# A change to a kernel

A Trainium2 kernel in raw Bass. Each change is traced through the code before it is run; then its result is given, and at the end why.

## The inputs

From the reference program:

~~~python
kernel_name = 'mk_perceiver_d1_seqx_r2_0c1513'
~~~

The reference program's inputs, by name, type and shape:

~~~text
x: float32 [16, 64, 512]
ctx_1024: float32 [16, 512, 512]
L0_xattn_Wq: float32 [512, 512]
L0_xattn_bq: float32 [512]
L0_xattn_Wk: float32 [512, 512]
L0_xattn_bk: float32 [512]
L0_xattn_Wv: float32 [512, 512]
L0_xattn_bv: float32 [512]
L0_xattn_Wo: float32 [512, 512]
L0_xattn_bo: float32 [512]
L0_attn_Wqkvg: float32 [2048, 512]
L0_attn_bqkvg: float32 [2048]
L0_attn_wave_frequency: float32 [16]
L0_attn_wave_damping: float32 [16]
L0_attn_wave_phase: float32 [16]
L0_attn_field_coupling: float32 [16, 16]
L0_attn_Wout: float32 [512, 512]
L0_attn_bout: float32 [512]
L0_ffn_W1: float32 [2048, 512]
L0_ffn_b1: float32 [2048]
L0_ffn_W2: float32 [512, 2048]
L0_ffn_b2: float32 [512]
~~~

## The kernel

This version passes the check below. Parts that the changes do not touch are left out, as marked.

~~~python
from contextlib import ExitStack
from concourse import bass, mybir
F32 = mybir.dt.float32
F32R = mybir.dt.float32r
I8 = mybir.dt.int8
ALU = mybir.AluOpType
ACT = mybir.ActivationFunctionType
AX = mybir.AxisListType
P = 128
B, T, D = 16, 64, 512
S = 512
SC = S // P
# ... lines 13 to 18 left out
NT = B * T // P
DC = D // P
FC = FF // P
# ... lines 22 to 33 left out
def perceiver_kernel(nc, x, ctx, wq, wk, wv, woT, bo, wgT, bg, freq, damp, phase, coup, woutT, bout, w1T, w2T, b2,
                     small, out):
    st = ExitStack()
    with st:
# ... lines 38 to 60 left out
        def f(ap):
            return ap.bitcast(F32)
# ... lines 63 to 73 left out
        mix_hi = sb("mix_hi", [P, P], F32R)
        mix_lo = sb("mix_lo", [P, P], F32R)
        ident = sb("ident", [P, P])
        ones = sb("ones", [P, 1])
# ... lines 78 to 86 left out
        b1c = sb("b1c", [P, FC])
        bqg = sb("bqg", [P, 2, DC])
# ... lines 89 to 97 left out
        wabs = sb("wabs", [P, 8])
        winv = sb("winv", [P, 4])
# ... lines 100 to 126 left out
        ((wvo_hi, wvo_lo, s_t, work, prob, at, amsb, amt_hi, amt_lo, wab_late),
# ... lines 128 to 130 left out
         (wab, turns, sum_k, sum_q, bias_x, sum_p)) = region(
# ... lines 132 to 141 left out
            [("wab", [P, 3, FF], F32), ("turns", [P, H, CT], F32), ("sum_k", [P, D], F32), ("sum_q", [P, D], F32),
             ("bias_x", [P, D], F32), ("sum_p", [P, D // 2], F32)])
        bank = [st.enter_context(nc.psum_tensor(f"bank{n}", [P, 512], F32)) for n in range(8)]
        small_in, bo_in, wo_in, wv_in = map(sem, ("small_in", "bo_in", "wo_in", "wv_in"))
        wst_in = [sem(f"wst_in{n}") for n in range(3)]
        wab_in = [sem(f"wab_in{n}") for n in range(3)]
# ... lines 148 to 154 left out
        consts, par_in, tpos_ok = sem("consts"), sem("par_in"), sem("tpos_ok")
# ... lines 156 to 159 left out
        sums_ok, sumq_ok, qbias_ps, qbias_ok, u_ps, ctok_sum, ctok_ok, xbias_ps, xbias_ok, xres_ok = map(sem, (
            "sums_ok", "sumq_ok", "qbias_ps", "qbias_ok", "u_ps", "ctok_sum", "ctok_ok", "xbias_ps", "xbias_ok",
            "xres_ok"))
        abs_ok, abssum_ps, scale_ok, scaled_ok, tern_ok, lag_turned, late_in = map(sem, (
            "abs_ok", "abssum_ps", "scale_ok", "scaled_ok", "tern_ok", "lag_turned", "late_in"))
# ... lines 165 to 171 left out
        prob_turned, at_ok, am_ps, am_ok, amt_ps, amt_hi_ok, amt_lo_ok, att_ps, x1_ok = map(sem, (
            "prob_turned", "at_ok", "am_ps", "am_ok", "amt_ps", "amt_hi_ok", "amt_lo_ok",
            "att_ps", "x1_ok"))
# ... lines 175 to 215 left out
        def w_chunk(k):
            q = k % 4
            return rows(w1T)[:, q, :] if k < 4 else rows(w2T)[:, 4 * q:4 * q + 4, :]
        def w_place(k, at):
            return at if k < 4 else at.rearrange("p (c n) -> p c n", c=4)
# ... lines 221 to 229 left out
            return 4 + t if t < 4 else t - 2
        def first_xn(t):
            return xn6[:, t, :] if t < NT - 2 else xn[:, t - NT + 2, :]
        lags = nc.dram_tensor("lags", (2, H, 2 * T), F32, kind="Internal").ap()
        def wvo_bank(d):
            return bank[(4, 5, 6, 4)[d]]
        def ctx_bank(j):
            return bank[(0, 1, 3, 5)[j]]
        def wst_tile(k):
            return wst2[:, k % 3, :] if k % 3 < 2 else wst[:, 3, :]
        block = st.enter_context(nc.Block())
        @block.sync
        def _(sp):
            def first_loads(o):
                sp.dma_start(wqraw[:, o, :], rows(wq)[:, o, :]).then_inc(wqk_in[o], 16)
                sp.dma_start(wkraw[:, o, :], rows(wk)[:, o, :]).then_inc(wqk_in[o], 16)
                if o == 0:
                    sp.dma_start(cols[:, :, :], small[0]).then_inc(small_in, 16)
                    for n, a in enumerate((freq, damp, phase)):
                        sp.dma_start(wpar[:, n, :], a.partition_broadcast(P)).then_inc(par_in, 16)
# ... lines 250 to 258 stand in the diff
                first_loads(o)
            for k in range(3):
                abs_load(k)
            sp.dma_start(woraw[:, :, :], rows(woT)).then_inc(wo_in, 16)
            sp.dma_start(bias_x[:, :], bo.partition_broadcast(P)).then_inc(bo_in, 16)
            def raw_load(i):
                both = ctx[2 * i:2 * i + 2].rearrange("b (m j) e -> j (b m) e", j=BLK)
                for g in (0, 2, 1, 3):
                    sp.dma_start(raw_pair(i)[BLK * g:BLK * g + BLK, :, :],
                                 both[:, :, 2 * BLK * g:2 * BLK * g + 2 * BLK]).then_inc(raw_in[i % 2], 16)
            def ctx_load(b):
                sp.dma_start(ctx_tile(b), rows(ctx[b])).then_inc(ctx_in[b % 6], 16)
            ctx_load(0)
# ... lines 272 to 284 stand in the diff
                if i == 2:
                    sp.wait_ge(ctok_ok, 1)
                    sp.wait_ge(mix_ok, 1)
                    sp.wait_ge(norm_ok, 1)
                else:
# ... lines 290 to 295 stand in the diff
                    for m, part in enumerate((lag_hi, lag_lo)):
                        sp.dma_start(lags[m, :, T:2 * T], lag_none[0:H, :]).then_inc(lag_put, 16)
                        sp.dma_start(lags[m, :, 0:T], f(part[0:H, :])).then_inc(lag_put, 16)
            for n in range(4):
                if n == 0:
                    sp.wait_ge(block_ok, DC * (NT - 1))
                elif n == 1:
                    sp.wait_ge(am_ps, NT - 2)
                elif n == 3:
                    sp.wait_ge(block_ok, DC * NT)
                sp.dma_start(wg_tile(n), rows(wgT[n])).then_inc(wg_in[n], 16)
            sp.wait_ge(abs_ok, 2 * DC)
            sp.dma_start(bkb[:, :], bg[0].partition_broadcast(P)).then_inc(kvb_in, 16)
            sp.dma_start(bvb[:, :], bg[1].partition_broadcast(P)).then_inc(kvb_in, 16)
            sp.dma_start(bias_o[:, :], bout.partition_broadcast(P)).then_inc(bout_in, 16)
            for k in range(2 * DC):
                if k < 3:
                    sp.wait_ge(wg_lo_ok[k + 1], DC)
                else:
                    sp.wait_ge(tern_ok, k - 2)
                ternary_load(k)
            sp.wait_ge(v_ps, NT)
            sp.wait_ge(lag_put, 64)
            for m, part in enumerate((toe_hi, toe_lo)):
                shifted = bass.AP(tensor=lags.tensor, offset=m * H * 2 * T, ap=[[1, T], [2 * T, H], [1, T]])
                for q in range(2):
                    sp.dma_start(f(part[q * T:q * T + T, :, (1 - q) * T:(1 - q) * T + T]),
                                 shifted).then_inc(toe_in, 16)
            sp.wait_ge(tern_ok, 2 * DC)
            sp.dma_start(woutraw[:, :, :], rows(woutT)).then_inc(wout_in, 16)
            sp.wait_ge(conv_ps, H)
            sp.dma_start(bias_2[:, :], b2.partition_broadcast(P)).then_inc(b2_in, 16)
            for t in range(NT):
                sp.wait_ge(final_ok, t + 1)
                sp.dma_start(out_v[:, t, :], resid[:, t, :]).then_inc(stored, 16)
            sp.wait_ge(stored, 16 * NT)
        @block.gpsimd
        def _(pool):
            steps = [0]
            def link(ins):
# ... lines 336 to 348 stand in the diff
            pool.wait_ge(tpos_ok, 2)
            pool.iota(tpos[:, NC:CT], pattern=[[1, 1]], base=T - 1, channel_multiplier=-1,
                      allow_small_or_imprecise_dtypes=True).then_inc(tpos_ok, 1)
            def bc(row):
                return row.unsqueeze(2).to_broadcast([P, H, CT])
            pool.wait_ge(tpos_ok, 3)
            pool.tensor_scalar(tpos[:, :], tpos[:, :], 0.0, None, ALU.max).then_inc(tpos_ok, 1)
            pool.wait_ge(tpos_ok, 4)
            pool.wait_ge(par_in, 64)
            link(pool.tensor_tensor(targ[:, :, :], bc(wpar[:, 0, :]), tpos[:, :].unsqueeze(1).to_broadcast([P, H, CT]),
                                    ALU.mult))
            pool.tensor_tensor(targ[:, :, :], targ[:, :, :], bc(wpar[:, 2, :]), ALU.add).then_inc(tpos_ok, 1)
            def rstd(n):
                pool.wait_ge(ln_var, n + 1)
                pool.tensor_tensor(ln_rs[:, n:n + 1], ln_ve[:, n:n + 1], neg_half[:, :], ALU.pow).then_inc(ln_rstd, 1)
                pool.wait_ge(ln_rstd, 2 * n + 1)
                pool.tensor_scalar(ln_nb[:, n:n + 1], ln_mv[:, n, 0:1], ln_rs[:, n:n + 1], -1.0, ALU.mult,
                                   ALU.mult).then_inc(ln_rstd, 1)
            for t in range(NT):
                rstd(t)
            def attn_bias(t):
                pool.wait_ge(xbias_ok, 1)
# ... lines 371 to 414 left out
        def _(act):
# ... lines 416 to 430 left out
                act.activation(in_blocks(m1_hi[:, e, 0:D // 2]), blocks_first(bank[e][:, 0:D // 2]),
                               ACT.Copy).then_inc(m1_hi_ok, 1)
                act.activation(m1_hi[:, e, D // 2:D], bank[e][:, D // 2:D], ACT.Copy).then_inc(m1_hi_ok, 1)
            def wvo_hi_part(d):
                act.wait_ge(wvo_ps, d + 1)
                act.activation(wvo_hi[:, d, :], wvo_bank(d)[:, :], ACT.Copy).then_inc(wvo_hi_ok, 1)
            def first_tiles(ts):
                for t in ts:
                    ln_apply(t, t, first_xn(t))
            def first_xt(ts):
                for t in ts:
                    xt_part(t, t, turn_bank(t))
            def q_part(n):
                d, h = q_piece(n)
                act.wait_ge(q_ps, n + 1)
                act.activation(qT[:, d, half(h)], q_bank(n)[:, :], ACT.Identity, bias=qbias[:, d:d + 1],
                               scale=1.0).then_inc(q_ok, 1)
            first_tiles((0, 1, 2, 3, 4, 5))
            first_xt((0, 1, 2, 3))
            first_tiles((6, 7))
# ... lines 451 to 458 stand in the diff
            first_xt((6, 7))
            act.wait_ge(qbias_ok, 1)
            q_part(0)
            abs_part(1)
            q_part(1)
            abs_part(2)
            act.wait_ge(sumq_ok, DC)
            q_part(2)
            q_part(3)
# ... lines 468 to 474 stand in the diff
            q_part(6)
            q_part(7)
            def split_hi(n, hi, a, b):
                act.wait_ge(wg_in[n], 16)
                act.activation(hi[:, a:b, :], wg_tile(n)[:, a:b, :], ACT.Copy).then_inc(wg_hi_ok[n], b - a)
            def mt_part(i, j):
                act.wait_ge(ctx_turned, DC * i + j + 1)
                if i or j >= 2:
                    act.wait_ge(scored, DC * i + 2 * (j // 2) - 1)
                act.activation(mt[:, j % 2, :], ctx_bank(j)[:, :], ACT.Copy).then_inc(mt_ok, 1)
            def scores_part(p):
                act.wait_ge(scored, DC * (p + 1))
                if p:
                    act.wait_ge(exp_ok, p)
                    act.wait_ge(topk, 8 * p - 6)
                else:
                    act.wait_ge(ctok_ok, 1)
                act.activation(s_t[:, :], bank[2][:, :], ACT.Identity, bias=ctok[:, p:p + 1],
                               scale=1.0).then_inc(scores_ok, 1)
            def keep_exp(p):
# ... lines 495 to 497 left out
                act.activation(prob[:, :], s_t[:, :], ACT.Exp, bias=nmax[:, :], scale=SCALE).then_inc(exp_ok, 1)
            def at_part(p):
                act.wait_ge(prob_turned, p + 1)
                if p:
                    act.wait_ge(am_ps, p)
                act.activation(at[:, :, :, :], bank[4][:, :].rearrange("p (c b n) -> p b c n", c=SC, b=2),
                               ACT.Copy).then_inc(at_ok, 1)
            def am_part(p):
                act.wait_ge(am_ps, p + 1)
                if p:
                    act.wait_ge(amt_ps, p)
                act.activation(amsb[:, :], bank[5][:, :], ACT.Copy).then_inc(am_ok, 1)
            def amt_hi_part(p):
                act.wait_ge(amt_ps, p + 1)
                if p:
                    act.wait_ge(att_ps, p)
                act.activation(amt_hi[:, :], bank[7][:, :], ACT.Copy).then_inc(amt_hi_ok, 1)
            def ln2_apply(t):
                if t == 7:
                    act.wait_ge(xres_ok, NT)
                elif t:
# ... lines 519 to 534 stand in the diff
                if i >= 2:
                    am_part(i - 2)
                mt_part(i, 0)
                mt_part(i, 1)
                if i >= 2:
                    amt_hi_part(i - 2)
                if i >= 3:
# ... lines 542 to 551 stand in the diff
                if i == NT - 1:
                    split_hi(0, wk_hi, 0, DC)
                if i >= 1:
                    at_part(i - 1)
                if i >= 2:
                    ln2_apply(i - 2)
                scores_part(i)
# ... lines 559 to 568 stand in the diff
            amt_hi_part(6)
            split_hi(1, wv_hi, DC // 2, DC)
            at_part(7)
            act.wait_ge(scored, DC * NT)
            split_hi(2, wgq_hi, 0, DC)
            split_hi(3, wgg_hi, 0, DC)
            am_part(7)
            amt_hi_part(7)
            ln2_apply(6)
            xt_part(NT + 6, 6, ln2_bank(6))
            ln2_apply(7)
            def scale_part(k):
                act.wait_ge(scale_ok, 1)
                act.wait_ge(wst_in[k % 3], 16 * (k // 3 + 1))
                v = wst_tile(k)
                act.activation(v, v, ACT.Copy, scale=winv[:, 2 + k // 4:3 + k // 4]).then_inc(scaled_ok, 1)
            for t in range(NT):
                act.wait_ge(kb_ok, t + 1)
                if t >= 2:
                    act.wait_ge(dep_lo_ok, t - 1)
                if t < 2:
# ... lines 590 to 600 left out
            act.wait_ge(small_in, 48)
            for n in range(2 * DC):
# ... lines 603 to 606 left out
                act.activation(qfT[:, c, tokens], bank[4 + n % 4][:, :], ACT.Relu, bias=bqg[:, 0, c:c + 1],
# ... lines 608 to 612 left out
                act.activation(xn[:, n % 2, :], bank[4 + n % 4][:, :], ACT.Exp, bias=bqg[:, 0, c:c + 1],
# ... lines 614 to 624 left out
            for n in range(2 * DC + 1):
                if n < 2 * DC:
# ... lines 627 to 630 left out
                    act.activation(gate[:, n % 2, :], bank[6 + n % 2][:, :], ACT.Sigmoid, bias=bqg[:, 1, c:c + 1],
# ... lines 632 to 646 left out
                if n == 2 * DC - 1:
                    act.wait_ge(rinv_ok, NT)
                    act.activation(rsum[:, :], ones[:, :], ACT.Gelu)
# ... lines 650 to 655 left out
            for n in range(2 * FC):
# ... lines 657 to 661 left out
                act.activation(g32[:, n % 2, :], bank[n % 2][:, :], ACT.Gelu, bias=b1c[:, n % FC:n % FC + 1],
# ... lines 663 to 666 left out
        def _(dve):
            steps = [0]
            def link(ins):
                steps[0] += 1
                ins.then_inc(dve_step, 1)
                dve.wait_ge(dve_step, steps[0])
            def bc(row, n):
                return row.unsqueeze(2).to_broadcast([P, H, n])
# ... lines 675 to 712 left out
            dve.wait_ge(small_in, 16)
            link(dve.tensor_tensor(bqk[:, :], cols[:, 0, :], cols[:, 1, :], ALU.mult))
            link(dve.tensor_reduce(bqk1[:, :], bqk[:, :], AX.X, ALU.add))
            dve.wait_ge(par_in, 64)
            dve.tensor_reduce(nmax[0:H, :], cpl[0:H, :], AX.X, ALU.max, negate=True).then_inc(cmax_ok, 1)
# ... lines 718 to 725 left out
            dve.tensor_copy(qbias[:, :], bank[4][:, 0:DC + 1]).then_inc(qbias_ok, 1)
# ... lines 727 to 732 left out
            link(dve.tensor_scalar(z, u, 2.0, None, ALU.add))
            link(dve.reciprocal(z2, z))
            link(dve.tensor_tensor(z, u, z2, ALU.mult))
            link(dve.tensor_tensor(z2, z, z, ALU.mult))
            link(dve.memset(q, 0.0))
            for k in range(19, 1, -2):
                link(dve.scalar_tensor_tensor(out=q, in0=q, scalar=1.0 / k, in1=z2, op0=ALU.add, op1=ALU.mult))
            link(dve.scalar_tensor_tensor(out=q, in0=q, scalar=1.0, in1=z, op0=ALU.add, op1=ALU.mult))
            link(dve.tensor_scalar(a, wpar[:, 1, :], 0.0, None, ALU.max))
            link(dve.scalar_tensor_tensor(out=a, in0=q, scalar=2.0, in1=a, op0=ALU.mult, op1=ALU.add))
            dve.wait_ge(tpos_ok, 5)
            dve.tensor_tensor(tdec[:, :, :], bc(a, CT), tpos[:, :].unsqueeze(1).to_broadcast([P, H, CT]),
                              ALU.mult).then_inc(dec_ok, 1)
            link(dve.tensor_scalar(turns[:, :, :], targ[:, :, :], 1.0 / TWO_PI, ROUND, ALU.mult, ALU.add))
            link(dve.tensor_scalar(turns[:, :, :], turns[:, :, :], -ROUND, 1.0, ALU.add, ALU.mult))
            for part in (PI_HI, PI_MID, PI_LO):
                link(dve.scalar_tensor_tensor(out=targ[:, :, :], in0=turns[:, :, :], scalar=-part,
                                              in1=targ[:, :, :], op0=ALU.mult, op1=ALU.add))
            absolute(targ[:, :, :], targ[:, :, :]).then_inc(arg_ok, 1)
            dve.wait_ge(cexp_ok, 1)
            link(dve.reciprocal(rinv[0:H, 0:1], rsum[0:H, :]))
# ... lines 754 to 760 stand in the diff
                dve.wait_ge(u_ps, 1)
                if t != 6:
                    dve.wait_ge(ctok_sum, (t + 2) % NT)
                dve.scalar_tensor_tensor(out=sum_q[:, :], in0=bank[5][:, :], scalar=1.0, in1=first_xn(t),
                                         op0=ALU.mult, op1=ALU.mult, accum_out=ctok[:, t:t + 1]).then_inc(ctok_sum, 1)
            def xbias_sum():
                dve.wait_ge(wo_in, 16)
                dve.wait_ge(qbias_ok, 1)
                for o in range(DC):
                    row_sum(sum_k, woraw, 2, o).then_inc(sums_ok, 1)
                    dve.wait_ge(sums_ok, DC + o + 1)
            def xbias_part():
                dve.wait_ge(xbias_ps, 1)
                dve.wait_ge(bo_in, 16)
                dve.wait_ge(ctok_sum, 2)
                dve.tensor_tensor(xn[:, 1, :], bias_x[:, :], bank[7][:, :], ALU.add).then_inc(xbias_ok, 1)
            def mix_part():
                dve.wait_ge(coup_ps, 1)
                cview = bank[6][:, 0:H].unsqueeze(2).to_broadcast([P, H, E8])
                mview = mask8[:, :].unsqueeze(1).to_broadcast([P, H, E8])
                link(dve.tensor_tensor(cpr[:, :].rearrange("p (h e) -> p h e", e=E8), cview, mview, ALU.mult))
                link(dve.tensor_copy(mix_hi[:, :], cpr[:, :]))
                dve.tensor_tensor(mix_lo[:, :], cpr[:, :], f(mix_hi[:, :]), ALU.subtract).then_inc(mix_ok, 1)
# ... lines 784 to 798 left out
            def norm_part():
                dve.wait_ge(norm_ps, 1)
                dve.wait_ge(kern_ok, 3)
                link(dve.tensor_reduce(rnorm[:, :], bank[4][:, 0:P].rearrange("p (h c) -> p h c", h=H), AX.X, ALU.add))
                link(dve.tensor_scalar(rnorm[:, :], rnorm[:, :], 1e-8, None, ALU.max))
                link(dve.reciprocal(rnorm[:, :], rnorm[:, :]))
                dve.tensor_tensor(klag[:, :], klag[:, :], rnorm[:, :], ALU.mult).then_inc(norm_ok, 1)
            norm_part()
            token_part(4)
            token_part(5)
            dve.wait_ge(ctok_sum, NT)
            dve.tensor_scalar(ctok[:, :], ctok[:, :], qbias[:, DC:DC + 1], None, ALU.add).then_inc(ctok_ok, 1)
            dve.wait_ge(ctok_ok, 1)
            def wvo_lo_part(d):
                dve.wait_ge(wvo_hi_ok, d + 1)
                dve.tensor_tensor(wvo_lo[:, d, :], wvo_bank(d)[:, :], f(wvo_hi[:, d, :]),
                                  ALU.subtract).then_inc(wvo_lo_ok, 1)
            def lag_parts():
                dve.wait_ge(lag_turned, 1)
                spread = bank[5][0:H, T:2 * T]
                dve.tensor_copy(lag_hi[0:H, :], spread).then_inc(lag_ok, 1)
                dve.wait_ge(lag_ok, 1)
# ... lines 821 to 827 stand in the diff
            def ternary(k):
                dve.wait_ge(scaled_ok, k + 1)
                to = (w1t if k < 4 else w2t)[:, :, :].rearrange("p c n -> p (c n)")
                dve.tensor_scalar(to[:, k % 4 * FF:k % 4 * FF + FF], wst_tile(k), 1.0, -1.0, ALU.min,
                                  ALU.max).then_inc(tern_ok, 1)
            def split_lo(n, lo, hi, a=0, b=DC):
                for c in range(a, b):
                    dve.wait_ge(wg_hi_ok[n], c + 1)
                    dve.tensor_tensor(lo[:, c, :], wg_tile(n)[:, c, :], f(hi[:, c, :]),
                                      ALU.subtract).then_inc(wg_lo_ok[n], 1)
            def add_att(p):
                dve.wait_ge(xres_ok, p + 1)
                dve.wait_ge(att_ps, p + 1)
                dve.wait_ge(rinv_ok, p + 1)
                dve.scalar_tensor_tensor(out=resid[:, p, :], in0=bank[6][:, :], scalar=rinv[:, p:p + 1],
                                         in1=resid[:, p, :], op0=ALU.mult, op1=ALU.add).then_inc(x1_ok, 1)
            def ln2_stats(t):
                dve.wait_ge(x1_ok, t + 1)
                layer_stats(NT + t, t)
            def top8(p, k):
# ... lines 848 to 868 left out
                dve.wait_ge(amt_hi_ok, p + 1)
                dve.tensor_tensor(amt_lo[:, :], bank[7][:, :], f(amt_hi[:, :]), ALU.subtract).then_inc(amt_lo_ok, 1)
            def block_part(i, q):
                if q == 0:
                    dve.wait_ge(raw_in[i % 2], 64 * (i // 2 + 1))
                if i or q:
                    dve.wait_ge(scored, DC * i + 2 * q)
                else:
                    dve.wait_ge(q_ps, 2 * DC)
                for par in range(2):
                    dve.transpose(out=mt[:, 2 + par, :].rearrange("p (m i) -> p m i", i=BLK),
                                  in_=raw_pair(i)[:, 16 * par:16 * par + 16, BLK * q:BLK * q + BLK]).then_inc(block_ok, 1)
            for i in range(NT):
                block_part(i, 0)
                if i == 0:
                    block_part(0, 1)
                    wvo_lo_part(0)
                    continue
                top8(i - 1, 0)
                top8(i - 1, 1)
# ... lines 889 to 905 stand in the diff
                if i >= 2:
                    add_att(i - 2)
                    ln2_stats(i - 2)
                if i == NT - 1:
                    split_lo(0, wk_lo, wk_hi)
            top8(7, 0)
            top8(7, 1)
            top8(7, 2)
            top8(7, 3)
            kept_part(7)
            amt_lo_part(6)
            xt_lo_part(NT + 5, 5, ln2_bank(5))
            rinv_part(7)
            split_lo(1, wv_lo, wv_hi)
            dve.wait_ge(am_ps, NT)
            split_lo(2, wgq_lo, wgq_hi)
            add_att(6)
            amt_lo_part(7)
            ln2_stats(6)
            add_att(7)
            ln2_stats(7)
            dve.wait_ge(kvb_in, 32)
            dve.wait_ge(att_ps, NT)
            def deposit(t):
                dve.wait_ge(dep_hi_ok, t + 1)
                dve.tensor_tensor(dep_lo[:, t, :], xn[:, t % 2, :], f(dep_hi[:, t, :]),
                                  ALU.subtract).then_inc(dep_lo_ok, 1)
            for t in range(NT):
                feat = xn[:, t % 2, :]
                dve.wait_ge(k_ps, t + 1)
                dve.tensor_tensor(k_raw[:, t, :], bank[2 * (t % 2)][:, :], bkb[:, :], ALU.add).then_inc(kb_ok, 1)
                if t:
                    deposit(t - 1)
# ... lines 939 to 944 stand in the diff
                if t == 1:
                    xt_lo_part(NT + 7, 7, ln2_bank(7))
                dve.wait_ge(kact_ok, 2 * t + 2)
                dve.scalar_tensor_tensor(out=feat, in0=feat, scalar=1.0, in1=k_raw[:, t, :], op0=ALU.min,
                                         op1=ALU.add).then_inc(kfeat_ok, 1)
                dve.wait_ge(kfeat_ok, t + 1)
                dve.wait_ge(vb_ok, t + 1)
                dve.tensor_tensor(feat, feat, v_raw[:, t, :], ALU.mult).then_inc(dep_ok, 1)
            deposit(NT - 1)
            ternary(NT - 1)
            def q_feature(n):
                c, tokens = piece(n)
                dve.wait_ge(qact_ok, 2 * n + 2)
                dve.scalar_tensor_tensor(out=qfT[:, c, tokens], in0=xn[:, n % 2, :], scalar=1.0, in1=qfT[:, c, tokens],
                                         op0=ALU.min, op1=ALU.add).then_inc(qf_ok, 1)
            for n in range(2 * DC):
                q_feature(n)
            dve.wait_ge(tern_ok, 8)
            for h in range(1, H, 2):
                dve.wait_ge(conv_ps, h + 1)
# ... lines 965 to 1023 left out
                    dve.tensor_tensor(resid[:, t, :], bank[down_bank(t)][:, :], resid[:, t, :],
                                      ALU.add).then_inc(final_ok, 1)
        @block.tensor
        def _(pe):
            def three(to, w_hi, w_lo, x_hi, x_lo, first, last):
                pe.matmul(to, w_hi, x_lo, start=first, stop=False)
                pe.matmul(to, w_lo, x_hi, start=False, stop=False)
                return pe.matmul(to, w_hi, x_hi, start=False, stop=last)
            def turn(to, tile):
                for c in range(DC):
                    ins = pe.transpose(to[:, token(c)], tile[:, token(c)], ident[:, :])
                return ins
            def m1_step(o):
                pe.wait_ge(wqk_in[o], 32)
                for e in range(DC):
                    ins = pe.matmul(bank[e][:, :], wqraw[:, o, token(e)], wkraw[:, o, :], start=(o == 0),
                                    stop=(o == DC - 1))
                    if o == DC - 1:
                        ins.then_inc(m1_ps, 1)
            def turn_first(t):
                pe.wait_ge(ln_ready, t + 1)
# ... lines 1045 to 1053 stand in the diff
            pe.wait_ge(sump_ok, 1)
            pe.wait_ge(xt_lo_ok, 1)
            for e in range(DC):
                pe.matmul(bank[4][:, e:e + 1], (sum_p if e < 2 else sum_k)[:, token(e)], ones[:, :], start=True,
                          stop=True)
            pe.matmul(bank[4][:, DC:DC + 1], bqk1[:, :].to_broadcast([P, P]), ones[:, :], start=True,
                      stop=True).then_inc(qbias_ps, 1)
            def q_product(n):
                d, h = q_piece(n)
                if h:
                    pe.wait_ge(xt_lo_ok, NT)
                if n >= 4:
                    pe.wait_ge(q_ok, n - 3)
                for e in range(DC):
                    if n == 0:
                        pe.wait_ge(m1_lo_ok, 2 * e + 2)
                    ins = three(q_bank(n)[:, :], m1_hi[:, e, token(d)], m1_lo[:, e, token(d)], xt_hi[:, e, half(h)],
                                xt_lo[:, e, half(h)], e == 0, e == DC - 1)
                ins.then_inc(q_ps, 1)
            turn_first(4)
# ... lines 1074 to 1080 left out
            pe.wait_ge(sumq_ok, DC)
            pe.matmul(bank[5][:, :], ones[:, :].to_broadcast([P, P]), sum_q[:, :], start=True,
                      stop=True).then_inc(u_ps, 1)
            def coupling():
                pe.wait_ge(cpr_ok, 2)
                pe.wait_ge(xt_lo_ok, 7)
                pe.matmul(bank[6][:, 0:H], cpr[0:H, :], ident[0:H, 0:H], start=True, stop=True).then_inc(coup_ps, 1)
            def x_bias():
                pe.wait_ge(sums_ok, 2 * DC)
                pe.wait_ge(xt_lo_ok, NT)
                pe.matmul(bank[7][:, :], ones[:, :].to_broadcast([P, P]), sum_k[:, :], start=True,
                          stop=True).then_inc(xbias_ps, 1)
            def norms():
                pe.wait_ge(kern_ok, 3)
                pe.wait_ge(qbias_ok, 1)
                pe.matmul(bank[4][:, 0:P], ones[:, :].to_broadcast([P, P]), habs[:, :, :].rearrange("p h c -> p (h c)"),
                          start=True, stop=True).then_inc(norm_ps, 1)
            def lag_turn():
                pe.wait_ge(wvo_lo_ok, 2)
                pe.wait_ge(norm_ok, 1)
                pe.wait_ge(mt_ok, 2 * DC)
# ... lines 1102 to 1109 stand in the diff
                    if d == 0:
                        pe.wait_ge(wo_in, 16)
                        pe.wait_ge(wv_in, 16)
                        pe.wait_ge(norm_ok, 1)
                    elif d == 1:
                        pe.wait_ge(mt_ok, DC)
                    elif d == 2:
                        pe.wait_ge(mix_ok, 1)
                    else:
                        pe.wait_ge(wvo_lo_ok, 1)
                for v in vs:
                    ins = pe.matmul(wvo_bank(d)[:, :], wvraw[:, v, token(d)], woraw[:, v, :], start=(v == 0),
                                    stop=(v == DC - 1))
                if vs[-1] == DC - 1:
                    ins.then_inc(wvo_ps, 1)
            for n in range(3, 2 * DC):
                if n == 5:
                    coupling()
                if n == 6:
                    x_bias()
# ... lines 1130 to 1159 left out
            def chunk(i, j):
# ... lines 1161 to 1172 left out
                else:
                    pe.wait_ge(am_ok, i - 1)
# ... lines 1175 to 1177 left out
            def score(pair, s):
                if s % 2:
                    pe.wait_ge(block_ok, DC * pair + s + 1)
                else:
                    pe.wait_ge(mt_ok, DC * pair + s + 2)
                if s == 0:
                    if pair:
                        pe.wait_ge(scores_ok, pair)
# ... lines 1186 to 1188 left out
                for par in range(2):
                    b = 2 * pair + par
# ... lines 1191 to 1193 left out
            def weigh(pair):
                pe.wait_ge(at_ok, pair + 1)
                if pair == 0:
                    pe.wait_ge(lag_ok, 2)
                else:
                    pe.wait_ge(am_ok, pair)
                pe.wait_ge(mt_ok, DC * min(pair + 2, NT))
                for c in range(SC):
                    for par in range(2):
                        ins = pe.matmul(bank[5][par * T:par * T + T, :], at[:, par, c, :],
                                        ctx_tile(2 * pair + par)[:, c, :], start=(c == 0), stop=(c == SC - 1))
                ins.then_inc(am_ps, 1)
            def join(pair):
                pe.wait_ge(am_ok, pair + 1)
                if pair:
                    pe.wait_ge(amt_lo_ok, pair)
                else:
                    pe.wait_ge(xbias_ok, 1)
                turn(bank[7], amsb).then_inc(amt_ps, 1)
            def project(pair):
                pe.wait_ge(amt_lo_ok, pair + 1)
                if pair == 0:
# ... lines 1216 to 1223 stand in the diff
                ins.then_inc(att_ps, 1)
            def turn_prob(pair):
                pe.wait_ge(kept_ok, pair + 1)
                if pair:
                    pe.wait_ge(at_ok, pair)
                else:
                    pe.wait_ge(wvo_lo_ok, DC)
                if pair >= 2:
                    pe.wait_ge(xt_lo_ok, NT + min(pair - 1, 5))
                turn(bank[4], prob).then_inc(prob_turned, 1)
            def ln2_turn(t):
                pe.wait_ge(ln_ready, NT + t + 1)
                if t < 5:
                    pe.wait_ge(at_ok, t + 2)
                elif t == 5:
                    pe.wait_ge(mt_ok, DC * NT)
# ... lines 1240 to 1246 stand in the diff
                chunk(i, 0)
                chunk(i, 1)
                chunk(i, 2)
                if i >= 2:
                    join(i - 2)
# ... lines 1252 to 1259 stand in the diff
                    project(i - 2)
                if i == 0:
                    wvo_step(0, whole)
                if i == 1:
                    wvo_step(3, whole)
                    lag_turn()
                if i >= 1:
                    turn_prob(i - 1)
                score(i, 2)
                score(i, 3)
                if i >= 1:
                    weigh(i - 1)
                if i == 0:
                    wvo_step(1, whole)
                    wvo_step(2, whole)
            ln2_turn(5)
            k_product(0, (0, 1))
            join(6)
            k_product(0, (2, 3))
            k_product(1, whole)
            turn_prob(7)
            project(6)
            weigh(7)
            v_product(0, (0, 1))
# ... lines 1284 to 1294 stand in the diff
            def features(to, hi, lo, n):
                c, tokens = piece(n)
                for d in range(DC):
                    ins = three(to, hi[:, d, token(c)], lo[:, d, token(c)], xt_hi[:, d, tokens], xt_lo[:, d, tokens],
                                d == 0, d == DC - 1)
                return ins
            for n in range(2 * DC):
                if n >= 4:
                    pe.wait_ge(qact_ok, 2 * n - 6)
                features(bank[4 + n % 4][:, :], wgq_hi, wgq_lo, n).then_inc(wq_ps, 1)
            pe.wait_ge(dep_lo_ok, NT)
            pe.wait_ge(toe_zero, 4)
            pe.wait_ge(toe_in, 64)
            for h in range(H):
                if h >= 4:
                    pe.wait_ge(conv_odd_ok if h % 2 else conv_ok, h // 2 - 1)
                to = bank[h % 4][:, 0:NT * HD].rearrange("p (n c e) -> p n c e", n=NT, c=DC)
                three(to, toe_hi[:, h, :], toe_lo[:, h, :], dep_view(dep_hi, h), dep_view(dep_lo, h), True,
                      True).then_inc(conv_ps, 1)
            def wave_out(t):
# ... lines 1315 to 1334 left out
            for n in range(2 * DC + 1):
# ... lines 1336 to 1348 left out
                if n:
# ... lines 1350 to 1353 left out
                    three(bank[2 + m % 2][:, :], mix_hi[:, :], mix_lo[:, :], cvt_hi[:, m % 2, :], cvt_lo[:, m % 2, :],
# ... lines 1355 to 1395 left out
def kernel(x, ctx_1024, L0_xattn_Wq, L0_xattn_bq, L0_xattn_Wk, L0_xattn_bk, L0_xattn_Wv, L0_xattn_bv, L0_xattn_Wo,
# ... lines 1397 to 1425 left out
    for name, v in arrays.items():
        arrays[name] = v = np.ascontiguousarray(v)
        ins[name] = nc.dram_tensor(name, v.shape, mybir.dt.from_np(v.dtype), kind="ExternalInput").ap()
    out = nc.dram_tensor("out", (B, T, D), F32, kind="ExternalOutput").ap()
    small = [ins.pop(n) for n in ("attn_bias_cols", "b1_cols", "wave_bias_cols")]
    perceiver_kernel(nc, small=small, out=out, **ins)
    r = run_bass_kernel_spmd(nc, [arrays], core_ids=[0])
    return r.results[0]["out"]
~~~

## The check

Each version is built for the chip and then run in the instruction-level simulator with its race detector on. The run must end, and the outputs must be finite and agree with the reference within bounds. A version can fail by a data race, a semaphore race, a deadlock, NaN or inf, wrong values, a read of memory that it has not written, or a refusal by the build. The simulator fills memory that was never written with NaN and refuses most reads of bytes that still belong to an earlier tile. The race detector takes semaphore waits and drains, with what follows from them, as order. Queue order serves between TensorE's matmuls and transposes, except in the row-tile case below; on another engine it does not order a compute instruction's write after an earlier compute instruction's read, whatever the distance. It also counts as data races, when nothing orders them, two engines on one PSUM bank and 32-partition quadrant, reads included; two matmuls from different row tiles of one tiling mode into one bank and quadrant; and two Pool instructions in which different Q7 cores both read or both write the same 16 partitions, the cores being counted from each operand's start partition. A wait on an engine's compute instruction covers its earlier compute instructions. Most reads of SBUF or PSUM bytes last written under another tensor's name are refused, padding included.

## Change 1, to the kernel above

~~~diff
--- before.py
+++ after.py
@@ -250,9 +250,7 @@
                     sp.dma_start(cpl[0:H, :], coup).then_inc(par_in, 16)
                 sp.dma_start(resid[:, 2 * o:2 * o + 2, :], x_v[:, 2 * o:2 * o + 2, :]).then_inc(x_in[o], 16)
             def abs_load(k):
-                if k >= 3:
-                    sp.wait_ge(abs_ok, k - 2)
-                sp.dma_start(w_place(k, wab[:, k % 3, :]), w_chunk(k)).then_inc(wab_in[k % 3], 16)
+                sp.dma_start(w_place(k, wab[:, k, :]), w_chunk(k)).then_inc(wab_in[k], 16)
             def ternary_load(k):
                 sp.dma_start(w_place(k, wst_tile(k)), w_chunk(k)).then_inc(wst_in[k % 3], 16)
             for o in range(DC):
@@ -272,13 +270,9 @@
             ctx_load(1)
             raw_load(0)
             sp.dma_start(wvraw[:, :, :], rows(wv)).then_inc(wv_in, 16)
-            abs_load(3)
-            abs_load(4)
             raw_load(1)
             ctx_load(2)
             ctx_load(3)
-            sp.dma_start(b1c[:, :], small[1]).then_inc(small_in, 16)
-            sp.dma_start(bqg[:, :, :], small[2]).then_inc(small_in, 16)
             for i in range(2, NT):
                 sp.wait_ge(block_ok, DC * (i - 1))
                 raw_load(i)
@@ -290,6 +284,9 @@
                     sp.wait_ge(am_ps, i - 2)
                 ctx_load(2 * i)
                 ctx_load(2 * i + 1)
+                if i == 2:
+                    sp.dma_start(b1c[:, :], small[1]).then_inc(small_in, 16)
+                    sp.dma_start(bqg[:, :, :], small[2]).then_inc(small_in, 16)
                 if i == 3:
                     sp.wait_ge(lag_ok, 2)
                     sp.wait_ge(tpos_ok, 5)
@@ -336,13 +333,14 @@
                 steps[0] += 1
                 ins.then_inc(pool_step, 1)
                 pool.wait_ge(pool_step, steps[0])
+            pool.memset(f(mix_hi[:, :]), 0.0).then_inc(consts, 1)
             link(pool.memset(ident[:, :], 0.0))
             pool.affine_select(out=ident[:, :], in_=ident[:, :], compare_op=ALU.not_equal, fill=1.0, base=0,
                                pattern=[[-1, P]], channel_multiplier=1).then_inc(consts, 1)
             pool.memset(neg_half[:, :], -0.5).then_inc(consts, 1)
             pool.memset(half_pi[:, :], TWO_PI / 4).then_inc(consts, 1)
             pool.memset(ones[:, :], 1.0).then_inc(consts, 1)
-            pool.wait_ge(consts, 4)
+            pool.wait_ge(consts, 5)
             pool.memset(lag_none[:, :], 0.0).then_inc(tpos_ok, 1)
             pool.iota(tpos[:, 0:NC], pattern=[[P, NC]], base=0, channel_multiplier=1,
                       allow_small_or_imprecise_dtypes=True).then_inc(tpos_ok, 1)
@@ -451,8 +449,8 @@
             for e in range(DC):
                 m1_hi_part(e)
             def abs_part(k):
-                act.wait_ge(wab_in[k % 3], 16 * (k // 3 + 1))
-                v = wab[:, k % 3, :]
+                act.wait_ge(wab_in[k], 16)
+                v = wab[:, k, :]
                 act.activation(v, v, ACT.Abs, accum_out=wabs[:, k:k + 1]).then_inc(abs_ok, 1)
             first_xt((4, 5))
             abs_part(0)
@@ -468,7 +466,7 @@
             act.wait_ge(dec_ok, 1)
             act.activation(tdec[:, :, :], tdec[:, :, :], ACT.Exp, scale=-1.0).then_inc(cos_ok, 1)
             act.wait_ge(arg_ok, 1)
-            act.wait_ge(consts, 4)
+            act.wait_ge(consts, 5)
             act.activation(targ[:, :, :], targ[:, :, :], ACT.Sin, bias=half_pi[:, :], scale=-1.0).then_inc(cos_ok, 1)
             q_part(4)
             q_part(5)
@@ -519,16 +517,11 @@
                     act.wait_ge(xn_turned, NT + t)
                 ln_apply(NT + t, t, ln2_xn(t))
             def late_load(k):
-                if k == 5:
-                    act.wait_ge(xbias_ok, 1)
-                    act.wait_ge(qbias_ok, 1)
-                else:
-                    act.wait_ge(abs_ok, k)
+                act.wait_ge(abs_ok, k)
                 act.dma_start(w_place(k, wab_late[:, :]), w_chunk(k)).then_inc(late_in, 16)
             def late_abs(k):
-                act.wait_ge(late_in, 16 * (k - 4))
+                act.wait_ge(late_in, 16 * (k - 2))
                 act.activation(wab_late[:, :], wab_late[:, :], ACT.Abs, accum_out=wabs[:, k:k + 1]).then_inc(abs_ok, 1)
-            late_load(5)
             for i in range(NT):
                 if i == 1:
                     wvo_hi_part(2)
@@ -542,10 +535,10 @@
                     xt_part(NT + i - 3, i - 3, ln2_bank(i - 3))
                 mt_part(i, 2)
                 mt_part(i, 3)
+                if 2 <= i <= 6:
+                    late_abs(i + 1)
                 if i == 0:
-                    abs_part(3)
-                    abs_part(4)
-                    act.wait_ge(abs_ok, 5)
+                    act.wait_ge(abs_ok, 3)
                     wvo_hi_part(0)
                 if i == 1:
                     wvo_hi_part(3)
@@ -559,10 +552,8 @@
                 keep_exp(i)
                 if i == 0:
                     wvo_hi_part(1)
-                if i < 3:
-                    late_abs(5 + i)
-                if i < 2:
-                    late_load(6 + i)
+                if 1 <= i <= 5:
+                    late_load(i + 2)
             am_part(6)
             xt_part(NT + 5, 5, ln2_bank(5))
             split_hi(1, wv_hi, 0, DC // 2)
@@ -754,7 +745,7 @@
             link(dve.tensor_scalar(cpl[0:H, :], cpl[0:H, :], rinv[0:H, 0:1], None, ALU.mult))
             dve.tensor_copy(cpr[0:H, :].rearrange("p (h e) -> p h e", e=E8),
                             cpl[0:H, :].unsqueeze(2).to_broadcast([H, H, E8])).then_inc(cpr_ok, 1)
-            dve.wait_ge(consts, 4)
+            dve.wait_ge(consts, 5)
             dve.tensor_reduce(mask8[:, :], ident[:, :].rearrange("p (h e) -> p e h", e=E8), AX.X,
                               ALU.add).then_inc(cpr_ok, 1)
             def token_part(t):
@@ -821,7 +812,7 @@
                 dve.tensor_tensor(lag_lo[0:H, :], spread, f(lag_hi[0:H, :]), ALU.subtract).then_inc(lag_ok, 1)
             def scales():
                 dve.wait_ge(abssum_ps, 1)
-                link(dve.tensor_reduce(winv[:, 0:2], bank[6][:, 0:2 * DC].rearrange("p (n k) -> p n k", n=2), AX.X,
+                link(dve.tensor_reduce(winv[:, 0:2], bank[5][:, 0:2 * DC].rearrange("p (n k) -> p n k", n=2), AX.X,
                                        ALU.add))
                 link(dve.tensor_scalar(winv[:, 0:2], winv[:, 0:2], 1.0 / (FF * D), 1e-8, ALU.mult, ALU.max))
                 dve.reciprocal(winv[:, 2:4], winv[:, 0:2]).then_inc(scale_ok, 1)
@@ -889,17 +880,15 @@
                 if i == 1:
                     wvo_lo_part(1)
                     wvo_lo_part(2)
-                if i == 3:
-                    scales()
                 top8(i - 1, 2)
                 if i >= 2:
                     amt_lo_part(i - 2)
                 top8(i - 1, 3)
                 kept_part(i - 1)
                 rinv_part(i - 1)
-                block_part(i, 1)
                 if i >= 3:
                     xt_lo_part(NT + i - 3, i - 3, ln2_bank(i - 3))
+                block_part(i, 1)
                 if i == 1:
                     wvo_lo_part(3)
                     lag_parts()
@@ -939,6 +928,7 @@
                     ternary(t - 1)
                 else:
                     xt_lo_part(NT + 6, 6, ln2_bank(6))
+                    scales()
                     split_lo(3, wgg_lo, wgg_hi)
                 dve.wait_ge(v_ps, t + 1)
                 dve.tensor_tensor(v_raw[:, t, :], bank[2 * (t % 2) + 1][:, :], bvb[:, :], ALU.add).then_inc(vb_ok, 1)
@@ -1045,9 +1035,12 @@
                 if t >= 4:
                     pe.wait_ge(xt_lo_ok, t - 1)
                 turn(turn_bank(t), first_xn(t)).then_inc(xn_turned, 1)
+            pe.wait_ge(consts, 1)
+            for n in range(8):
+                pe.matmul(bank[7][:, 0:P], f(mix_hi[:, :]), f(mix_hi[:, :]), start=True, stop=True)
             for o in range(DC - 1):
                 m1_step(o)
-            pe.wait_ge(consts, 4)
+            pe.wait_ge(consts, 5)
             for t in range(4):
                 turn_first(t)
             m1_step(DC - 1)
@@ -1102,8 +1095,8 @@
                 pe.transpose(bank[5][0:H, T:2 * T], klag[0:T, :], ident[0:T, 0:T]).then_inc(lag_turned, 1)
             def totals():
                 pe.wait_ge(abs_ok, 2 * DC)
-                pe.wait_ge(x1_ok, 1)
-                pe.matmul(bank[6][:, 0:2 * DC], ones[:, :].to_broadcast([P, P]), wabs[:, :], start=True,
+                pe.wait_ge(am_ok, NT)
+                pe.matmul(bank[5][:, 0:2 * DC], ones[:, :].to_broadcast([P, P]), wabs[:, :], start=True,
                           stop=True).then_inc(abssum_ps, 1)
             def wvo_step(d, vs):
                 if vs[0] == 0:
@@ -1216,8 +1209,6 @@
                     pe.wait_ge(wvo_lo_ok, DC)
                 else:
                     pe.wait_ge(x1_ok, pair)
-                if pair == 1:
-                    pe.wait_ge(scale_ok, 1)
                 for d in range(DC):
                     ins = three(bank[6][:, :], amt_hi[:, token(d)], amt_lo[:, token(d)], wvo_hi[:, d, :],
                                 wvo_lo[:, d, :], d == 0, d == DC - 1)
@@ -1240,7 +1231,7 @@
                 elif t == 6:
                     pe.wait_ge(at_ok, NT)
                 else:
-                    pe.wait_ge(am_ok, NT)
+                    pe.wait_ge(scale_ok, 1)
                 turn(ln2_bank(t), ln2_xn(t)).then_inc(xn_turned, 1)
             whole = tuple(range(DC))
             for i in range(NT):
@@ -1252,8 +1243,6 @@
                 chunk(i, 3)
                 if i >= 3:
                     ln2_turn(i - 3)
-                if i == 3:
-                    totals()
                 score(i, 0)
                 score(i, 1)
                 if i >= 2:
@@ -1284,11 +1273,13 @@
             join(7)
             v_product(0, (2, 3))
             project(7)
+            totals()
             v_product(1, whole)
             ln2_turn(6)
-            ln2_turn(7)
             for t in range(2, NT):
                 k_product(t, whole)
+                if t == 2:
+                    ln2_turn(7)
                 v_product(t, whole)
             pe.wait_ge(wg_lo_ok[2], DC)
             pe.wait_ge(xt_lo_ok, 2 * NT)
~~~

### Trace

1. The hunks in order.
   - SP `abs_load`: one slot per k, `wab_in[k]`, wait dropped.
   - SP: `abs_load(3)` and `abs_load(4)` removed; the `b1c` and `bqg` loads move to i == 2.
   - Pool: a memset of `mix_hi` increments `consts`, and the total becomes 5. Waits on `consts` go from 4 to 5 on Pool, ACT, DVE and PE.
   - ACT: `abs_part` indexes directly. `late_load` and `late_abs` now cover k = 3..7 in iterations 1..6, and the `xbias_ok`/`qbias_ok` waits go.
   - DVE: `scales()` moves to t == 0 of the k/v loop and reads bank 5. `xt_lo_part` moves ahead of `block_part(i, 1)`.
   - PE: eight matmuls of `mix_hi` into bank 7. `totals()` moves after `project(7)` into bank 5. `project(1)` loses a wait. `ln2_turn(7)` waits on `scale_ok` and follows `k_product(2)`.

2. `wab` slots. `wab` is [P, 3, FF], and only `for k in range(3): abs_load(k)` remains. Slots are 0, 1, 2 and semaphores `wab_in0..2`, each reaching 16 once. ACT runs `abs_part(0)`, `(1)` and `(2)`, each waiting 16 on its own semaphore. Indices are in bounds.

3. Waits lost on SP. `abs_load(3)` and `(4)` carried `abs_ok` >= 1 and >= 2, ahead of `raw_load(1)`, `ctx_load(2)` and `ctx_load(3)`. Could these loads now overwrite live bytes? `ctx_load(0)`, `ctx_load(1)` and `raw_load(0)` already ran with no such wait. The placement of raw pair 1 and ctx tiles 2 and 3 is in left-out lines, so this stays a residual risk. Their semaphores `raw_in[1]`, `ctx_in[2]` and `ctx_in[3]` are on first use.

4. `small_in`. DVE waits 16, meant for `cols`. Could the `b1c` load supply parts of that 16? The Trainium skill's DMA page says increments of two DMAs in flight on one semaphore can mix. The loads now follow SP's `wait_ge(ctok_ok, 1)` at i == 2. `ctok_ok` comes from DVE well after its `small_in` wait, so the 16 was met by `cols` alone. ACT's later wait for 48 needs all three loads. Closed.

5. `consts`. Pool issues the `mix_hi` memset (+1), then `link(memset ident)`, whose wait covers the earlier memset. `affine_select`, `neg_half`, `half_pi` and `ones` follow, giving 2, 3, 4, 5. PE's `wait_ge(consts, 1)` can be met only by the `mix_hi` memset, since the others issue after the link wait. The value 5 needs all of them.

6. Warm-up matmuls. Both operands are `f(mix_hi[:, :])`, fp32 zeros [128, 128], and the output is `bank[7][:, 0:P]`, 512 bytes in one bank. The memset writes under the same tensor name. Bank 7 is next written by `turn_first(3)` (4 + 3 = 7), on PE, in order with whole-array writes. ACT reads it only after `xn_turned`. The later DVE write of `mix_hi` follows `wait_ge(coup_ps, 1)`, a later PE instruction, so the reads are covered. Closed.

7. Late chain counts.
   - i = 1: `late_load(3)` waits `abs_ok` 3.
   - i = 2: `late_abs(3)` waits `late_in` 16 and makes `abs_ok` 4; then `late_load(4)`.
   - i = 5: `late_abs(6)` waits 64, then `late_load(7)` waits `abs_ok` 7.
   - i = 6: `late_abs(7)` waits 80 and makes `abs_ok` 8.

   Each load follows the previous abs, so no two loads are in flight together on `late_in`.

8. The dropped `xbias_ok`. `wab_late` shares a region with `sum_k`, `bias_x` and others. Is the first load, at i = 1, still after their readers? `scores_part(0)` at i = 0 has `act.wait_ge(ctok_ok, 1)`. On DVE, `ctok_ok` follows `norm_part` and the token sums. The call of `xbias_part` is left out, in or near lines 784 to 798, ahead of `norm_part` as its definition suggests. `turns` and `sum_q` are also used earlier on DVE. `qbias_ok` is waited on by ACT before `q_part(0)`. The ACT write at i = 0 ahead of `ctok_ok` is `wvo_hi_part(0)`, whose `abs_ok` >= 3 wait covers all three `wab` slots. `wab_late` now lives until i = 6; SP's `abs_ok` >= 8 wait before `bkb` still guards those later loads. No printed conflict.

9. DVE order swap at i >= 3. Does `xt_lo_part(NT+i-3)` need something that waits on `block_part(i, 1)`? It needs ACT `xt_part(i-3)`, which needs PE `ln2_turn(i-3)`, issued before `score(i, 0)`. At i = 3, `ln2_turn(0)` waits `at_ok` 2, set in iteration 2. ACT before it needs `mt_part(3, 1)` with `scored` 11, and `amt_hi_part(1)` with `join(1)`; both precede the scores. Of the scores, only `score(i, 3)` needs `block_part(i, 1)`. No cycle.

10. `totals` in bank 5. It waits `abs_ok` 8 and `am_ok` 8, so ACT's `am_part(7)` has read `weigh(7)`'s output. `ones` and `wabs` are written. `scales()` reads `bank[5][:, 0:8]` after `abssum_ps`. The removed `scale_ok` wait in `project(1)` guarded bank 6; that bank now has only `add_att(0)`, covered by `x1_ok` >= 1.

11. `ln2_turn(7)`. Its old `am_ok` wait fits bank 5. The new `scale_ok` wait follows DVE's read, and `totals` before it already carried `am_ok` 8. Later `features` in bank 5 follow the printed `xt_lo_ok` wait of 2*NT.

12. Does the tail deadlock? DVE at t = 0: `kb_ok` 1, then `xt_lo_part` for tile 6, which needs `ln2_turn(6)`, issued by PE before `k_product(2)`. Then `scales` needs `totals`, issued earlier still; it needs only `project(7)`, `am_part(7)` and `late_abs(7)`, all behind. `k_product(2)` reuses bank 0, freed by `kb_ok` 1. `ln2_turn(7)` then gets `scale_ok`, with no need of `vb_ok` or `kact_ok`. Even if ACT's left-out t < 2 work transposes tile 7 or scales chunks before its K activation, its suppliers (`scale_ok`, `wg_lo_ok[3]`, `xn_turned` 16) do not need `kact_ok`. DVE's `xt_lo_part` for tile 7 at t = 1 follows. No cycle.

13. Values. `winv` is ready before `scale_part`, which waits `scale_ok`; every chunk still contributes once to `wabs`. The arithmetic is unchanged. The riskiest new access is `late_load(3)` over the shared region, closed by `scores_part(0)`'s `ctok_ok` wait so far as the print shows; next is SP's earlier `raw_load(1)`. The forecast is a pass.

Verdict before the run: it passes the check (chance of passing: 75 in 100).

### Result

The version passed the check.

## Why change 1 passed

A near version failed with a semaphore race:

~~~text
SemaphoreRace: SP (I-87) increments semaphore 100:small_in from 16 to 32 and is not ordered after DVE (I-1243)'s wait for it >= 16, which can be met by SP (I-54) (incremented it to 16) and also by this update: on hardware the wait may pass after either.
~~~

From that version to this one:

~~~diff
--- before.py
+++ after.py
@@ -274,6 +274,4 @@
             ctx_load(2)
             ctx_load(3)
-            sp.dma_start(b1c[:, :], small[1]).then_inc(small_in, 16)
-            sp.dma_start(bqg[:, :, :], small[2]).then_inc(small_in, 16)
             for i in range(2, NT):
                 sp.wait_ge(block_ok, DC * (i - 1))
@@ -287,4 +285,7 @@
                 ctx_load(2 * i)
                 ctx_load(2 * i + 1)
+                if i == 2:
+                    sp.dma_start(b1c[:, :], small[1]).then_inc(small_in, 16)
+                    sp.dma_start(bqg[:, :, :], small[2]).then_inc(small_in, 16)
                 if i == 3:
                     sp.wait_ge(lag_ok, 2)
~~~

`small_in` is shared by three loads: `cols`, then `b1c` and `bqg`. DVE's `dve.wait_ge(small_in, 16)` is meant for `cols` alone.

The near version issues the last two loads right after `ctx_load(3)`. There the message says SP's increment from 16 to 32 "is not ordered after DVE (I-1243)'s wait for it >= 16". The message shows the race: an update that can also meet a wait races unless it is ordered after that wait or after the increments that the wait counted. The Trainium skill's DMA page adds that two DMAs in flight on one semaphore can fill each other's counts.

In the kernel before the change, the loads stood after `abs_load(4)`, which waited for `abs_ok` >= 2. ACT's second `abs_part` follows its `act.wait_ge(qbias_ok, 1)`, and DVE raises `qbias_ok` after its `small_in` wait. Removing `abs_load(3)` and `abs_load(4)` took that order away.

The passing version issues both loads under `if i == 2:`. By then SP has passed `sp.wait_ge(block_ok, DC * (i - 1))`, here 4, and `sp.wait_ge(ctok_ok, 1)`. Both are raised by DVE later in its program than the `small_in` wait. ACT's `act.wait_ge(small_in, 48)` needs all three loads, 3 x 16, so it cannot pass early.

On a chip. No chip run of this version is shown, and a pass in the simulator leaves that open.

The trace in hindsight. Step 4 decided it: it asked whether `b1c` could supply part of the 16 and closed that with `ctok_ok`. The `block_ok` wait of 4 at i == 2 gives the same order earlier. Step 3 counted the removed `abs_ok` waits correctly as 1 and 2 but did not say that they had also ordered the `small_in` loads. Step 13 ranked `late_load(3)` as the riskiest access, while the near version's run shows the `small_in` loads as a place that does break. Steps 3, 8, 11 and 12 rested partly on left-out lines: buffer placement, the call of `xbias_part`, `ln2_bank` and the k/v waits. The pass settles those doubts for the simulator only.

To carry over. When a change removes loads together with their waits, check whether later DMAs on the same queue that share a semaphore relied on those waits to stay after another engine's wait for a smaller count, or after the increments that this wait counted.
